# A change to a kernel

A Trainium2 kernel in raw Bass. Each change is traced through the code before it is run; then its result is given, and at the end why.

## The inputs

From the reference program:

~~~python
kernel_name = 'mk_perceiver_d2_seqx_r8_67aae6'
~~~

The reference program's inputs, by name, type and shape:

~~~text
x: float32 [1, 64, 128]
ctx_1024: float32 [1, 6272, 128]
mask_SxS2_ik0: int32 [64, 6272]
L0_xattn_W_q: float32 [128, 1024]
L0_xattn_W_k: float32 [128, 1024]
L0_xattn_W_v: float32 [128, 1024]
L0_xattn_W_o: float32 [1024, 128]
L0_attn_qkv: float32 [384, 128]
L0_attn_wo: float32 [128, 128]
L0_ffn_router_w: float32 [8, 128]
L0_ffn_gate_w: float32 [8, 512, 128]
L0_ffn_up_w: float32 [8, 512, 128]
L0_ffn_down_w: float32 [8, 128, 512]
L1_xattn_Wq: float32 [128, 1024]
L1_xattn_Wk: float32 [128, 1024]
L1_xattn_Wv: float32 [128, 1024]
L1_xattn_Wo: float32 [1024, 128]
L1_xattn_bo: float32 [128]
L1_attn_Wq: float32 [128, 128]
L1_attn_Wk: float32 [128, 128]
L1_attn_Wv: float32 [128, 128]
L1_attn_Wb: float32 [128, 4]
L1_attn_conv_w_q: float32 [128, 4]
L1_attn_conv_w_k: float32 [128, 4]
L1_attn_conv_w_v: float32 [128, 4]
L1_attn_fir_short_w: float32 [4, 32, 5]
L1_attn_fir_long_w: float32 [4, 32, 64]
L1_attn_mlp_w1: float32 [144, 128]
L1_attn_mlp_b1: float32 [128]
L1_attn_mlp_w2: float32 [128, 4]
L1_attn_mlp_b2: float32 [4]
L1_attn_logit_temp: float32 [1]
L1_attn_conv_res_logit: float32 [4]
L1_attn_rms_w: float32 [32]
L1_attn_Wo: float32 [128, 128]
L1_ffn_W_in: float32 [128, 512]
L1_ffn_b_in: float32 [512]
L1_ffn_W_out: float32 [512, 128]
L1_ffn_b_out: float32 [128]
~~~

## The kernel

This version passes the check below. Parts that the changes do not touch are left out, as marked.

~~~python
from contextlib import ExitStack
from functools import partial
import numpy as np
import concourse.bass as bass
from concourse import mybir
P = 128
S = 64
D = 128
H = 16
DK = 64
PAIRS = H // 2
NK = 6272
# ... lines 13 to 106 left out
def build(nc, dram):
    with ExitStack() as ctx:
# ... lines 109 to 111 left out
        def sem(name):
            if name not in sems:
                sems[name] = ctx.enter_context(nc.semaphore(name))
            return sems[name]
# ... lines 116 to 191 left out
        sm = probs[:, 0, 0:8 * S].rearrange("p (h t) -> p h t", h=8)
        sm2 = probs[:, 1, 0:8 * S].rearrange("p (h t) -> p h t", h=8)
        smx = sb("smx", [P, 8])
        ssum = sb("ssum", [P, 8])
# ... lines 196 to 487 left out
        def flash_dve(dve, L, aside={}):
            base = L * STEPS
            def maximum(n):
# ... lines 491 to 503 left out
                else:
                    added = zero[:].broadcast_to([P, CK])
# ... lines 506 to 534 left out
            def invert(r):
                dve.wait_ge(sem("den_added"), base + (CH - 1) * RT + r + 1)
                dve.reciprocal(rden[:, r:r + 1], den[:, r:r + 1]).then_inc(sem("den_inverted"), 1)
# ... lines 538 to 561 left out
        def channel_scales_dve(dve, seq):
# ... lines 563 to 569 left out
            seq(dve.reciprocal(ch_scale[:], whole))
# ... lines 571 to 598 left out
        def descale_dve(dve, seq, L, kappa):
            seq(dve.reciprocal(descale[:, L:L + 1], kappa))
# ... lines 601 to 816 left out
        def turn_u_pe(pe, L, tiles):
            for r in tiles:
                pe.wait_ge(sem("u_scaled"), L * RT + r + 1)
                bank = 0 if r == RT - 1 else 4 + r // 4
                col = 0 if r == RT - 1 else r % 4 * P
                ins = pe.transpose(ps[:, bank, col:col + P], U[:, r, :], ident)
            ins.then_inc(sem("u_turned"), 1)
        def turn_u_dve(dve, L):
            dve.wait_ge(sem("u_turned"), 3 * L + 3)
            dve.wait_ge(sem("ch_back"), 2)
            dve.tensor_scalar(UT[:, RT - 1, :], ps[:, 0, 0:P], u_back[:], None,
                              ALU.mult).then_inc(sem("ut_last"), 1)
        def turn_u_act(act, L):
            def scale(r):
                act.wait_ge(sem("den_inverted"), L * RT + r + 1)
                act.wait_ge(sem("u_added"), L * STEPS + (CH - 1) * RT + r + 1)
                act.activation(U[:, r, :], U[:, r, :], ACT.Copy, scale=rden[:, r:r + 1]).then_inc(sem("u_scaled"), 1)
            def copy(half, a, b):
                act.wait_ge(sem("u_turned"), 3 * L + half + 1)
                act.activation(UT[:, a:b, :].rearrange("p r c -> p (r c)"), ps[:, 4 + half, 0:(b - a) * P], ACT.Copy,
                               scale=u_back[:]).then_inc(sem("ut_copied"), 1)
            for r in range(RT - 2):
                scale(r)
            act.wait_ge(sem("ch_back"), 2)
            copy(0, 0, 4)
            scale(RT - 2)
            scale(RT - 1)
            copy(1, 4, RT - 1)
        @block.tensor
        def _(pe):
            pe.wait_ge(sem("cleared"), 2)
            keep_busy(pe, 10)
            loaded(pe, "cst")
            norm_pe(pe, 0)
            loaded(pe, "in0")
            pe.wait_ge(sem("ln_xnT"), 1)
            fold_q_pe(pe, 0, xnT)
            keep_busy(pe, 11)
            flash_pe(pe, 0)
            turn_u_pe(pe, 0, range(4, RT - 1))
            loaded(pe, "out0")
            project_pe(pe, 0, 0)
            loaded(pe, "par")
            pe.wait_ge(sem("y_added"), 1)
            pe.matmul(ps[:, 6, 0:D], C("pairs"), xn[:], start=True, stop=True).then_inc(sem("y_paired"), 1)
            loaded(pe, "in1")
            fold_weights_pe(pe, 0)
            norm_pe(pe, 1)
            pe.wait_ge(sem("ln_xnT"), 2)
            loaded(pe, "small_attn")
            pe.matmul(ps[:, 2, 0:2 * D], xnT[:], a_w[:, 0:2 * D], start=True, stop=True)
            pe.matmul(ps[:, 3, 0:D], xnT[:], a_w[:, 2 * D:3 * D], start=True, stop=True).then_inc(sem("a_given"), 1)
            fold_weights_pe(pe, 1)
            pe.wait_ge(sem("a_made"), A_MADE["rotated"])
            pe.transpose(ps[:, 6, 0:P], qk[:, 0:D], ident)
            pe.transpose(ps[:, 6, P:2 * P], qk[:, D:2 * D], ident).then_inc(sem("a_given"), 1)
            stay_warm(pe, 7, 3)
            pe.wait_ge(sem("a_made"), A_MADE["kexp"])
            pe.wait_ge(sem("w_qk_ready"), 4)
            for half in range(2):
                for hh in range(2):
                    dims = slice((2 * hh + half) * DD, (2 * hh + half + 1) * DD)
                    ins = pe.matmul(ps[hh * S:(hh + 1) * S, 3 + half, 0:4 * S], aqT[dims, 0:S], kexp[dims, :, :],
                                    start=True, stop=True)
# ... lines 881 to 887 stand in the diff
                                       ident)
                ins.then_inc(sem("a_given"), 1)
            for half in range(2):
                pe.wait_ge(sem("a_pcopied"), half + 1)
                for q in (half, 2 + half):
                    for r in range(2):
                        pr = 2 * q + r
                        hh, j = pr // 4, pr % 4
                        ins = pe.matmul(ps[q * DD:(q + 1) * DD, 5, 0:S], vblk[:, pr, :, :].rearrange("p r c -> p (r c)"),
                                        PT[:, j, hh * S:(hh + 1) * S], start=(r == 0), stop=(r == 1))
            ins.then_inc(sem("a_given"), 1)
            pe.wait_ge(sem("a_made"), A_MADE["oT"])
            pe.matmul(ps[:, 5, 128:256], oT[:].rearrange("p a s -> p (a s)"), a_w[:, 3 * D:4 * D],
                      start=True, stop=True).then_inc(sem("a_given"), 1)
            norm_pe(pe, 2)
            pe.wait_ge(sem("ln_xnT"), 3)
            loaded(pe, "par", "experts")
            pe.matmul(ps[:, 0, 0:EXPERTS], xnT[:], W("router"), start=True, stop=True).then_inc(sem("m_logits"), 1)
            def gate_up(e):
                if e >= 4:
                    pe.wait_ge(sem("m_h"), e - 3)
                for i, w in enumerate((gateT, upT)):
                    for f in range(FT):
                        for side in range(2):
                            at = (e * FT + f) * P + side * S
                            col = (i * FT + f) * S
                            ins = pe.matmul(ps[side * S:(side + 1) * S, GATE_BANKS[e % 4], col:col + S],
                                            w[:, at:at + S], xnT[:, 0:S], start=True, stop=True)
                ins.then_inc(sem("m_up"), 1)
            def down(pair):
                pe.wait_ge(sem("m_h"), 2 * pair + 2)
                for f in range(FT):
                    for side in range(2):
                        e = 2 * pair + side
                        ins = pe.matmul(ps[side * S:(side + 1) * S, DOWN_BANKS[pair], 0:D], hT[:, e % 4, f, :],
                                        downT[:, e * FT + f, :], start=(f == 0), stop=(f == FT - 1))
                ins.then_inc(sem("m_down"), 1)
            pe.wait_ge(sem("squares"), 3)
            pe.matmul(ps[:, 1, 2 * D:2 * D + 3], C("ones"), squares[:, 2:5], start=True, stop=True)
            for e in range(4):
                gate_up(e)
            pe.wait_ge(sem("m_chosen"), 1)
            pe.matmul(ps[:, 1, 0:2 * EXPERTS], C("ones", slice(0, S)), rt16[0:S, :], start=True,
                      stop=True).then_inc(sem("m_counts"), 1)
            for pair in range(2):
                down(pair)
                gate_up(4 + 2 * pair)
                gate_up(5 + 2 * pair)
            down(2)
            down(3)
            stay_warm(pe, 4, 1)
            pe.wait_ge(sem("m_summed"), 1)
            pe.matmul(ps[:, 3, 0:D], C("pairs"), xn[:], start=True, stop=True).then_inc(sem("m_paired"), 1)
            norm_pe(pe, 3)
            pe.wait_ge(sem("ln_xnT"), 4)
            flash_pe(pe, 1)
            turn_u_pe(pe, 1, range(4, RT - 1))
            loaded(pe, "out1")
            project_pe(pe, 1, 1)
            stay_warm(pe, 6, 1)
            pe.wait_ge(sem("o1_ready"), 1)
            pe.matmul(ps[:, 7, 0:S], o1, C("pairs")[:, 0:S], start=True, stop=True).then_inc(sem("o1_turned"), 1)
            stay_warm(pe, 6, 2)
            pe.wait_ge(sem("o1T_ready"), 1)
            fold_q_pe(pe, 2, o1T)
            stay_warm(pe, 6, 1)
            pe.wait_ge(sem("g_copied"), G_COPIED[2])
            for half in range(2):
                if half:
                    pe.wait_ge(sem("g_upper"), 5)
                for k in range(RT // 2):
                    for side in range(2):
                        rows = slice(side * S, (side + 1) * S)
                        ins = pe.matmul(ps[rows, 3 - half, k * S:(k + 1) * S], GT[:, half * RT // 2 + k, rows], o1T,
                                        start=True, stop=True)
                ins.then_inc(sem("b_scores"), 1)
            pe.wait_ge(sem("f_wq"), 2)
            for f in range(FT):
                ins = pe.transpose(ps[:, 5, f * P:(f + 1) * P], wqi[:, f, :], ident)
# ... lines 967 to 973 stand in the diff
                                       sm[:, 2 * j:2 * j + 2, :].rearrange("p a t -> p (a t)"), ident)
                ins.then_inc(sem("b_pturned"), 1)
            for half in range(2):
                pe.wait_ge(sem("b_pcopied"), half + 1)
                for a in range(2):
                    rows = slice(a * S, (a + 1) * S)
                    pe.matmul(ps[:, 2 * half + a, 0:2 * P], xn[rows, :],
                              PT[rows, 2 * half:2 * half + 2, :].rearrange("p j c -> p (j c)"), start=True,
                              stop=True).then_inc(sem("b_u"), 1)
            project_pe(pe, 1, 2)
            norm_pe(pe, 4)
            pe.wait_ge(sem("ln_xnT"), 5)
            pe.wait_ge(sem("d_convw"), 1)
            def conv(i, bank, col):
                for k in range(TAPS):
                    for side in range(2):
                        rows = slice(side * S, (side + 1) * S)
                        ins = pe.matmul(ps[rows, bank, col:col + S], conv_w[:, i, k, rows], xpad[:, k + 1:k + 1 + S],
                                        start=(k == 0), stop=(k == TAPS - 1))
                return ins
            def conv_twice(i, bank):
                for side in range(2):
                    channels = slice(side * S, (side + 1) * S)
                    for k in range(TAPS):
                        for later in range(2):
                            at = side ^ later
                            ins = pe.matmul(ps[at * S:(at + 1) * S, bank, side * (S + 1):(side + 1) * (S + 1)],
                                            conv_w[:, i, k, channels], xpad[:, k + later:k + later + S + 1],
                                            start=(k == 0), stop=(k == TAPS - 1))
                return ins
            def fir(first, last):
                for k in range(first, last):
                    for side in range(2):
                        rows = slice(side * S, (side + 1) * S)
                        ins = pe.matmul(ps[rows, 7, 0:S], vpad[:, side, 2 * k:2 * k + S], fir_long[:, k, side, :],
                                        start=(k == 0), stop=(k == FIR_L // 2 - 1))
                return ins
            def by_head(bank, left, right):
                for h in range(DH):
                    dims, side = slice(h * DD, (h + 1) * DD), h // 2
                    ins = pe.matmul(ps[side * S:(side + 1) * S, bank + h % 2, 0:S], left[dims, :], right[dims, :],
                                    start=True, stop=True)
                return ins
            def hop_y(level):
                for a in range(2):
                    for side in range(2):
                        rows = slice(side * S, (side + 1) * S)
                        ins = pe.matmul(ps[rows, 1, a * S:(a + 1) * S], X[rows, a, DD:], LT[rows, level, a, :],
                                        start=True, stop=True)
                ins.then_inc(sem("d_hop"), 1)
            def hop_x(level, right, width):
                for a in range(2):
                    for side in range(2):
                        rows = slice(side * S, (side + 1) * S)
                        ins = pe.matmul(ps[rows, 0, a * width:(a + 1) * width], LT[rows, level, a, :],
                                        right[rows, a, 0:width], start=True, stop=True)
                return ins
            conv(0, 0, 0)
            conv(1, 0, S).then_inc(sem("d_given"), 1)
            for side in range(2):
                rows = slice(side * S, (side + 1) * S)
                pe.matmul(ps[rows, 1, 3 * S:4 * S], W("wb")[:, rows], xnow, start=True, stop=True)
            conv_twice(2, 1).then_inc(sem("d_given"), 1)
            pe.matmul(ps[:, 2, 0:2 * S], C("ones", slice(0, 1)), C("tiny", slice(0, 1)).broadcast_to([1, 2 * S]),
                      start=True, stop=False)
# ... lines 1039 to 1087 left out
            pe.matmul(ps[:, 4, 0:DH * S], d_w[:, 4 * D:5 * D], xnow.unsqueeze(1).broadcast_to([P, DH, S]),
# ... lines 1089 to 1099 left out
            pe.matmul(ps[:, 5, 0:8], C("ones", slice(0, 1)), W("b2", slice(0, 1)).unsqueeze(1).broadcast_to([1, 2, 4]),
# ... lines 1101 to 1119 left out
            for i, rows in enumerate((tokens, slice(0, P))):
                n = rows.stop
                pe.wait_ge(sem("f_amx"), i + 1)
                pe.matmul(ps[:, 1 + i, 0:n], amx[rows, :].broadcast_to([n, P]), C("ident", rows)[:, 0:n], start=True,
# ... lines 1124 to 1141 left out
                    ins = pe.matmul(ps[half, 0, 0:S], wqo[:, f, half], hid[:, f, :], start=False, stop=(f == FT - 1))
            ins.then_inc(sem("f_y"), 1)
        @block.gpsimd
        def _(pool):
            steps = [0]
            def pseq(ins):
                steps[0] += 1
                ins.then_inc(sem("pool_step"), 1)
                pool.wait_ge(sem("pool_step"), steps[0])
            pool.memset(vblk[:], 0.0).then_inc(sem("vblk_cleared"), 1)
            pool.memset(alpha[:, 0:RT], 0.0)
            pool.memset(den[:], 0.0).then_inc(sem("cleared"), 1)
            pool.memset(U[:], 0.0).then_inc(sem("cleared"), 1)
            pool.memset(pows[:], -0.5)
            pool.memset(negmax[:, 0:RT], 3e38).then_inc(sem("cleared"), 1)
            pool.memset(ch_amax[:, CH + 1:CH + 2], 1e-20)
            pool.memset(zero[:], 0.0).then_inc(sem("zeroed"), 1)
            pool.memset(xpad[:], 0.0).then_inc(sem("pads"), 1)
            pool.memset(vpad[:], 0.0).then_inc(sem("pads"), 1)
            pool.wait_ge(sem("cleared"), 3)
            norm_pool(pool, 0)
            def mask(c):
                pool.wait_ge(sem(f"ld_mask{c}"), 16)
                pool.tensor_scalar(maskb[:, c * CK:(c + 1) * CK], mask_raw(c), 0.0, MASKED, ALU.is_equal,
                                   ALU.mult).then_inc(sem("mask_ready"), 1)
            def ctxT_upper(c):
                raw = ctxT_raw[:, c * CK:(c + 1) * CK]
                pseq(pool.tensor_tensor(raw, raw, ch_scale[:].broadcast_to([P, CK]), ALU.mult))
                pseq(pool.tensor_copy(ctxT_parts[:, 2 * c * CK:(2 * c + 1) * CK], raw))
            def ctxT_lower(c):
                pool.tensor_tensor(ctxT_parts[:, (2 * c + 1) * CK:(2 * c + 2) * CK], ctxT_raw[:, c * CK:(c + 1) * CK],
                                   ctxT_parts[:, 2 * c * CK:(2 * c + 1) * CK], ALU.subtract).then_inc(
                    sem("ctxT_ready"), 1)
            pool.wait_ge(sem("ld_mask0"), 16)
            part = slice(0, MASK_PART)
            pool.tensor_scalar(maskb[:, part], mask_raw(0)[:, part], 0.0, MASKED, ALU.is_equal, ALU.mult)
            bound_pool(pool, 0)
            part = slice(MASK_PART, CK)
            pool.tensor_scalar(maskb[:, part], mask_raw(0)[:, part], 0.0, MASKED, ALU.is_equal,
                               ALU.mult).then_inc(sem("mask_ready"), 1)
            pool.wait_ge(sem("ctxT_ready"), 1)
            ctxT_upper(1)
            ctxT_lower(1)
            for n in range(STEPS):
                if not on_pe(0, n) and not on_vector(0, n):
                    lower(pool, 0, n)
                if n == 0:
                    mask(1)
                c, part = 2 + (n - POOL_FROM) // 6, (n - POOL_FROM) % 6
                if n >= POOL_FROM and c < CH:
                    if part == 0:
                        ctxT_upper(c)
                    if part == 2:
                        ctxT_lower(c)
                    if part == 4:
                        mask(c)
            def quantise_weights(k, stage):
                w, q = ((win, wqi), (wout, wqo))[k]
                up, back = (wsc[:, m, k * FT:(k + 1) * FT].unsqueeze(2).broadcast_to([P, FT, D]) for m in range(2))
                if stage == 0:
                    pool.wait_ge(sem("f_scales"), 1)
                    pseq(pool.tensor_tensor(q, w[:], up, ALU.mult))
                elif stage == 1:
                    pseq(pool.tensor_scalar(q, q, ROUND, ROUND, ALU.add, ALU.subtract))
                elif stage == 2:
# ... lines 1207 to 1220 stand in the diff
                    for n in range(STEPS):
                        if not on_pe(1, n) and not on_vector(1, n):
                            lower(pool, 1, n)
                        if 12 <= n < 44 and n % 4 == 0:
                            quantise_weights((n - 12) // 16, (n - 12) // 4 % 4)
                        if n == 30:
                            loaded(pool, "par")
                            pool.tensor_copy(LT.rearrange("p l a t -> p (l a) t"),
                                             C("pairs")[:, 0:S].unsqueeze(1).broadcast_to([P, 2 * LEVELS, S])).then_inc(
                                sem("d_lt_ident"), 1)
                    loaded(pool, "delta", "conv")
                    pool.wait_ge(sem("o1T_ready"), 1)
                    pool.tensor_tensor(conv_w, conv_w, d_w[:, 0:3 * D].rearrange("p (i d) -> p i d", i=3).unsqueeze(
                        2).broadcast_to([P, 3, TAPS, D]), ALU.mult).then_inc(sem("d_convw"), 1)
            pool.wait_ge(sem("d_msq"), 1)
            pool.tensor_tensor(orn[:], oms[:], pows[:], ALU.pow).then_inc(sem("d_mrn"), 1)
            norm_pool(pool, 5)
        @block.scalar
        def _(act):
            steps = [0]
            def seq(ins):
                steps[0] += 1
                ins.then_inc(sem("act_step"), 1)
                act.wait_ge(sem("act_step"), steps[0])
            act.dma_start(wq[:], dram["wq0"]).then_inc(sem("ld_in0"), 16)
            act.dma_start(wkT[:], dram["wkT0"]).then_inc(sem("ld_wkT0"), 16)
            fold_q_act(act, 0)
            act.wait_ge(sem("cleared"), 3)
            flash_act(act, 0)
            turn_u_act(act, 0)
            project_act(act, 0)
            fold_weights_act(act)
            act.wait_ge(sem("w_qk_ready"), 4)
            seq(act.activation(scrap[:, 0:PAIRS * D], wq[:], ACT.Square, accum_out=squares[:, 3:4]))
            act.activation(scrap[:, 0:PAIRS * D], wkT[:].rearrange("p j d -> p (j d)"), ACT.Square,
                           accum_out=squares[:, 4:5]).then_inc(sem("squares"), 1)
            for half in range(2):
                act.wait_ge(sem("a_max"), half + 1)
                for k in range(4):
                    r = 4 * half + k
                    ins = act.activation(sm[:, r, :], sm2[:, r, :], ACT.Exp, bias=smx[:, r:r + 1])
                ins.then_inc(sem("a_exp"), 1)
            for half in range(2):
                act.wait_ge(sem("a_given"), A_GIVEN["pturned"] + half)
                act.copy(PT[:, 2 * half:2 * half + 2, :].rearrange("p j c -> p (j c)"),
                         ps[:, half, 0:2 * P]).then_inc(sem("a_pcopied"), 1)
            loaded(act, "par")
            seq(act.activation(tmpp[:, 0:1], W("temp"), ACT.Abs))
            seq(act.activation(tmpp[:, 1:2], tmpp[:, 0:1], ACT.Exp, scale=-1.0))
            act.activation(tmpp[:, 2:3], tmpp[:, 1:2], ACT.Ln, bias=1.0).then_inc(sem("d_ln"), 1)
            act.wait_ge(sem("m_nlog"), 1)
            act.activation(eprob[:], ps[:, 0, 0:EXPERTS], ACT.Exp, bias=nlog[:]).then_inc(sem("m_exp"), 1)
            for e in range(EXPERTS):
                act.wait_ge(sem("m_up"), e + 1)
                if e >= 4:
                    act.wait_ge(sem("m_h"), e - 3)
                act.activation(sg[:, e % 4, :], ps[:, GATE_BANKS[e % 4], 0:FT * S], ACT.Silu).then_inc(sem("m_silu"), 1)
            act.activation(sres[:, 1, :], W("res"), ACT.Exp, scale=-1.0).then_inc(sem("d_early"), 1)
            loaded(act, "delta")
            act.activation(w1s[:], w1s[:], ACT.Copy, scale=C("w1scale", slice(0, 16))).then_inc(sem("d_early"), 1)
            fold_q_act(act, 1)
            flash_act(act, 1)
            turn_u_act(act, 1)
            project_act(act, 1)
            fold_q_act(act, 2)
            for half in range(2):
                act.wait_ge(sem("b_max"), half + 1)
                for k in range(RT // 2):
                    r = half * RT // 2 + k
                    ins = act.activation(sm[:, r, :], ps[:, 3 - half, k * S:(k + 1) * S], ACT.Exp, bias=smx[:, r:r + 1])
                ins.then_inc(sem("b_exp"), 1)
            for half in range(2):
                act.wait_ge(sem("b_pturned"), half + 1)
                act.copy(PT[:, 2 * half:2 * half + 2, :].rearrange("p j c -> p (j c)"),
                         ps[:, 4 + 3 * half, 0:2 * P]).then_inc(sem("b_pcopied"), 1)
            for half in range(2):
                act.wait_ge(sem("b_u"), 2 * half + 2)
                act.copy(*context_half(half, 1)).then_inc(sem("ut_last"), 1)
            project_act(act, 2)
            act.activation(spare[:], C("tiny"), ACT.Silu)
            act.wait_ge(sem("d_given"), D_GIVEN["qk"])
            act.activation(qkc.rearrange("p a t -> p (a t)"), ps[:, 0, 0:2 * S], ACT.Silu).then_inc(sem("d_act"), 1)
# ... lines 1303 to 1337 left out
        def _(dve):
            steps = [0]
            def seq(ins):
                steps[0] += 1
                ins.then_inc(sem("dve_step"), 1)
                dve.wait_ge(sem("dve_step"), steps[0])
            loaded(dve, "x")
            norm_dve(dve, seq, 0)
            fold_q_dve(dve, seq, 0)
            dve.wait_ge(sem("cleared"), 3)
            flash_dve(dve, 0, {1: partial(g_lower_dve, dve, 0, slice(4 * P, 8 * P), 5)})
            turn_u_dve(dve, 0)
            project_dve(dve, 0)
            loaded(dve, "ffn")
            for i, w in enumerate((win, wout)):
                ins = dve.tensor_reduce(wamx[:, i * FT:(i + 1) * FT], w[:], AX, ALU.max, apply_absolute_value=True)
            seq(ins)
            loaded(dve, "par")
            dve.wait_ge(sem("y_ready"), 1)
            dve.scalar_tensor_tensor(xn[:], x[:], 0.5, ps[:, 3, 0:D], ALU.mult, ALU.add).then_inc(sem("y_added"), 1)
            dve.wait_ge(sem("y_paired"), 1)
            paired = ps[:, 6, 0:D]
            seq(dve.bn_stats(stats6[:], paired))
            seq(dve.bn_aggr(mv[:], stats6[:]))
            dve.tensor_scalar(veps[:], mv[:, 1:2], LN_EPS, None, ALU.add).then_inc(sem("ln_var"), 1)
            dve.tensor_scalar(xn[:], paired, mv[:, 0:1], None, ALU.subtract).then_inc(sem("ln_xn"), 1)
            seq(dve.tensor_copy(x[:], paired))
            dve.wait_ge(sem("ln_turned"), 2)
            dve.tensor_copy(xnT[:], ps[:, 7, 0:P]).then_inc(sem("ln_xnT"), 1)
            dve.wait_ge(sem("ln_rstd"), 2)
            seq(dve.tensor_scalar(half_r[:], C("half"), rstd[:], None, ALU.mult))
            dve.wait_ge(sem("a_given"), A_GIVEN["qkv"])
            heads = ps[:, 2, 0:2 * D].rearrange("p (h d) -> p h d", d=AD)
            r1, r2 = rot1.rearrange("p (h d) -> p h d", d=AD), rot2.rearrange("p (h d) -> p h d", d=AD)
            hd = AD // 2
            dve.scalar_tensor_tensor(r1, heads, rstd[:], C("cos").unsqueeze(1).broadcast_to([P, 2 * AH, AD]), ALU.mult,
                                     ALU.mult)
            dve.scalar_tensor_tensor(r2[:, :, 0:hd], heads[:, :, hd:AD], rstd[:],
                                     C("sin")[:, 0:hd].unsqueeze(1).broadcast_to([P, 2 * AH, hd]), ALU.mult, ALU.mult)
            seq(dve.scalar_tensor_tensor(r2[:, :, hd:AD], heads[:, :, 0:hd], rstd[:],
                                         C("sin")[:, hd:AD].unsqueeze(1).broadcast_to([P, 2 * AH, hd]), ALU.mult,
                                         ALU.mult))
            dve.tensor_tensor(qk, rot1, rot2, ALU.add).then_inc(sem("a_made"), 1)
            dve.wait_ge(sem("vblk_cleared"), 1)
            for r in range(2):
                ins = dve.tensor_tensor(vblk[:, r::2, r, :].rearrange("p q (a d) -> p q a d", a=2),
                                        ps[:, 3, 0:D].rearrange("p (q r a d) -> p q r a d", q=4, r=2, a=2)[:, :, r],
                                        half_r[:].unsqueeze(1).unsqueeze(3).broadcast_to([P, 4, 2, AD]), ALU.mult)
            seq(ins)
            dve.wait_ge(sem("a_given"), A_GIVEN["turned"])
            dve.tensor_copy(aqT, ps[:, 6, 0:P])
            dve.tensor_tensor(kexp, ps[:, 6, P:P + S].unsqueeze(1).broadcast_to([P, DH, S]),
                              C("head8").unsqueeze(2).broadcast_to([P, DH, S]), ALU.mult).then_inc(sem("a_made"), 1)
            def normalise(exp_name, name):
                dve.wait_ge(sem(exp_name), 1)
                seq(dve.tensor_reduce(ssum[:], sm, AX, ALU.add))
                seq(dve.reciprocal(smx[:], ssum[:]))
                dve.tensor_tensor(sm, sm, smx[:].unsqueeze(2).broadcast_to([P, 8, S]),
                                  ALU.mult).then_inc(sem(name), 1)
            for half in range(2):
                rs = slice(4 * half, 4 * half + 4)
                dve.wait_ge(sem("a_given"), A_GIVEN["scores"] + half)
                sc = ps[:, 3 + half, 0:4 * S].rearrange("p (h t) -> p h t", h=4)
                seq(dve.scalar_tensor_tensor(sm[:, rs, :], sc, 0.0, C("later").unsqueeze(1).broadcast_to([P, 4, S]),
                                             ALU.is_equal, ALU.max))
                seq(dve.scalar_tensor_tensor(sm2[:, rs, :], sm[:, rs, :], NEVER, sc, ALU.mult, ALU.add))
                dve.tensor_reduce(smx[:, rs], sm2[:, rs, :], AX, ALU.max, negate=True).then_inc(sem("a_max"), 1)
            for half in range(2):
# ... lines 1406 to 1414 stand in the diff
            dve.reciprocal(wsc[:, 1, :], wsc[:, 0, :]).then_inc(sem("f_scales"), 1)
            dve.wait_ge(sem("a_given"), A_GIVEN["out"])
            dve.tensor_copy(oT[:], ps[:, 5, 0:S].unsqueeze(1).broadcast_to([P, 2, S])).then_inc(sem("a_made"), 1)
            dve.wait_ge(sem("a_given"), A_GIVEN["y"])
            seq(dve.tensor_tensor(x[:], x[:], ps[:, 5, 128:256], ALU.add))
            norm_dve(dve, seq, 2)
            dve.wait_ge(sem("m_logits"), 1)
            dve.tensor_reduce(nlog[:], ps[:, 0, 0:EXPERTS], AX, ALU.max, negate=True).then_inc(sem("m_nlog"), 1)
            dve.wait_ge(sem("m_exp"), 1)
            seq(dve.max(top8[:], eprob[:]))
            seq(dve.max_index(topi[:], top8[:], eprob[:]))
            seq(dve.tensor_copy(topf[:], topi[:]))
            for k in range(2):
                dve.tensor_scalar(chosen[:, k, :], C("iota8"), topf[:, k:k + 1], None, ALU.is_equal)
                seq(dve.tensor_scalar(share[:, k, :], C("iota8"), topf[:, k:k + 1], top8[:, k:k + 1],
                                      ALU.is_equal, ALU.mult))
            dve.tensor_tensor(rt16[:, 0:EXPERTS], chosen[:, 0, :], chosen[:, 1, :], ALU.add)
            seq(dve.tensor_tensor(pairsum[:, 0:1], top8[:, 0:1], top8[:, 1:2], ALU.add))
            dve.tensor_tensor(share[:, 2, :], share[:, 0, :], share[:, 1, :], ALU.add)
            seq(dve.reciprocal(pairsum[:, 1:2], pairsum[:, 0:1]))
            dve.tensor_scalar(rt16[:, EXPERTS:], share[:, 2, :], pairsum[:, 1:2], None,
                              ALU.mult).then_inc(sem("m_chosen"), 1)
            def hidden(e):
                dve.wait_ge(sem("m_up"), e + 1)
                dve.wait_ge(sem("m_silu"), e + 1)
                if e >= 4:
                    dve.wait_ge(sem("m_down"), (e - 4) // 2 + 1)
                dve.tensor_tensor(hT[:, e % 4, :, :].rearrange("p f s -> p (f s)"), sg[:, e % 4, :],
                                  ps[:, GATE_BANKS[e % 4], FT * S:2 * FT * S], ALU.mult).then_inc(sem("m_h"), 1)
            def add_pair(pair):
                dve.wait_ge(sem("m_down"), pair + 1)
                return dve.scalar_tensor_tensor(xn[:], ps[:, DOWN_BANKS[pair], 0:D], pair_coef[:, 1, pair:pair + 1],
                                                xn[:], ALU.mult, ALU.add)
            hidden(0)
            hidden(1)
            dve.wait_ge(sem("m_counts"), 1)
            seq(dve.tensor_scalar(meanw[:], ps[:, 1, 0:EXPERTS], 1.0, None, ALU.max))
            seq(dve.reciprocal(coef[:], meanw[:]))
            seq(dve.tensor_tensor(meanw[:], coef[:], ps[:, 1, EXPERTS:2 * EXPERTS], ALU.mult))
            seq(dve.tensor_tensor(coef[:], meanw[:], rt16[:, 0:EXPERTS], ALU.mult))
            sides = coef[:].rearrange("p (j a) -> p a j", a=2)
            hidden(2)
            hidden(3)
            seq(dve.tensor_scalar(pair_coef[:, 0, :], sides[:, 0, :], C("half")[:, 0:1], None, ALU.mult))
            seq(dve.scalar_tensor_tensor(pair_coef[:, 1, :], sides[:, 1, :], C("half")[:, 1:2], pair_coef[:, 0, :],
                                         ALU.mult, ALU.add))
            bound_dve(dve, seq, 1, ps[:, 1, 2 * D:2 * D + 3])
            seq(dve.tensor_scalar(xn[:], x[:], 0.5, None, ALU.mult))
            hidden(4)
            hidden(5)
            seq(add_pair(0))
            seq(add_pair(1))
            hidden(6)
            hidden(7)
            seq(add_pair(2))
            add_pair(3).then_inc(sem("m_summed"), 1)
            dve.wait_ge(sem("m_paired"), 1)
            seq(dve.tensor_copy(x[:], ps[:, 3, 0:D]))
            norm_dve(dve, seq, 3)
            fold_q_dve(dve, seq, 1)
            def keep_o1():
                seq(dve.tensor_tensor(o1, xn[:], W("bo"), ALU.add))
                seq(dve.tensor_scalar(o1, o1, 0.5, None, ALU.mult))
                seq(dve.tensor_tensor(x[:], x[:], W("bo"), ALU.add))
            def residual_gate():
                dve.wait_ge(sem("d_early"), D_EARLY["res"])
                seq(dve.tensor_scalar(sres[:, 1, :], sres[:, 1, :], 1.0, None, ALU.add))
                seq(dve.reciprocal(sres[:, 2, :], sres[:, 1, :]))
            def temperature():
                dve.wait_ge(sem("d_ln"), 1)
                seq(dve.scalar_tensor_tensor(tmpp[:, 3:4], W("temp"), 0.0, tmpp[:, 2:3], ALU.max, ALU.add))
                seq(dve.tensor_scalar(tmpp[:, 3:4], tmpp[:, 3:4], 1e-6, None, ALU.add))
                seq(dve.reciprocal(rtemp[:], tmpp[:, 3:4]))
            dve.wait_ge(sem("cleared"), 5)
            dve.wait_ge(sem("zeroed"), 1)
            flash_dve(dve, 1, {1: partial(g_lower_dve, dve, 1, slice(4 * P, 8 * P), 5), 14: keep_o1, 20: residual_gate,
                               22: temperature})
            project_dve(dve, 1)
            turn_u_dve(dve, 1)
            dve.wait_ge(sem("y_ready"), 2)
            dve.tensor_tensor(o1, o1, ps[:, 3, 0:D], ALU.add).then_inc(sem("o1_ready"), 1)
            dve.wait_ge(sem("o1_turned"), 1)
            dve.tensor_copy(o1T, ps[:, 7, 0:S]).then_inc(sem("o1T_ready"), 1)
            fold_q_dve(dve, seq, 2)
            for half in range(2):
                dve.wait_ge(sem("b_scores"), half + 1)
                dve.tensor_reduce(smx[:, 4 * half:4 * half + 4],
                                  ps[:, 3 - half, 0:4 * S].rearrange("p (h t) -> p h t", h=4), AX, ALU.max,
                                  negate=True).then_inc(sem("b_max"), 1)
            for half in range(2):
# ... lines 1505 to 1513 stand in the diff
            project_dve(dve, 2)
            dve.wait_ge(sem("f_wturned"), 1)
            dve.tensor_copy(winq.rearrange("p f c -> p (f c)"), ps[:, 5, :]).then_inc(sem("f_wcopied"), 1)
            dve.wait_ge(sem("y_ready"), 3)
            seq(dve.tensor_tensor(x[0:S, :], x[0:S, :], ps[0:S, 3, 0:D], ALU.add))
            dve.wait_ge(sem("pads"), 2)
            norm_dve(dve, seq, 4)
            dve.wait_ge(sem("d_act"), D_ACT["qk"])
            dve.tensor_tensor(sq, qkc.rearrange("p a t -> p (a t)"), qkc.rearrange("p a t -> p (a t)"),
                              ALU.mult).then_inc(sem("d_dve"), 1)
            dve.wait_ge(sem("d_act"), D_ACT["tanh"])
            seq(dve.tensor_scalar(beta, tb, 0.5, 0.5, ALU.mult, ALU.add))
            dve.scalar_tensor_tensor(kbneg, qkc[:, 1, :], -1.0, beta, ALU.mult, ALU.mult).then_inc(sem("d_dve"), 1)
            dve.wait_ge(sem("d_given"), D_GIVEN["norm"])
            seq(dve.reciprocal(rn[:, 1, :], ps[:, 2, S:2 * S]))
            dve.tensor_tensor(qkh[:, 1, :], qkc[:, 1, :], rn[:, 1, :], ALU.mult).then_inc(sem("d_dve"), 1)
            dve.wait_ge(sem("d_act"), D_ACT["v"])
            dve.tensor_tensor(R[0:S, :], vpad[0:S, 0, FIR_L - 1:], beta[0:S, :], ALU.mult)
            seq(dve.tensor_tensor(R[S:P, :], vpad[S:P, 1, FIR_L - 1:], beta[S:P, :], ALU.mult))
            dve.wait_ge(sem("d_act"), D_ACT["root"])
            dve.tensor_tensor(R, R, root[:, 1, :], ALU.mult).then_inc(sem("d_dve"), 1)
            loaded(dve, "conv")
            dve.wait_ge(sem("d_lt_ident"), 1)
            def pair(level, given):
                mask = levels[:, level, :].bitcast(I32).unsqueeze(1).broadcast_to([P, 2, S])
                dve.copy_predicated(LT[:, level, :, :], mask, given).then_inc(sem("d_lt"), 1)
            def hop(level):
                dve.wait_ge(sem("d_hop"), 2 * level - 1)
                pair(level, ps[:, 1, 0:2 * S].rearrange("p (a t) -> p a t", a=2))
            def stat(b, k):
                return st[:, :, b, k].rearrange("p h b -> p b h")
            def heads_of(t, b):
                return t[:, b, :].rearrange("p b (h d) -> p b h d", h=2)
            def sums(b):
                seq(dve.tensor_reduce(stat(b, 0), heads_of(br, b), AX, ALU.add))
                dve.tensor_reduce(stat(b, 2), heads_of(br, b), AX, ALU.add, apply_absolute_value=True)
            def center(b):
                for one in range(b.start, b.stop):
                    c, g = (t[:, one, :].rearrange("p (h d) -> p h d", h=2) for t in (cen, br))
                    total = st[:, :, one, 0].unsqueeze(2).broadcast_to([P, 2, DD])
                    ins = dve.scalar_tensor_tensor(c, total, -1.0 / DD, g, ALU.mult, ALU.add)
                seq(ins)
                seq(dve.tensor_tensor(cen[:, b, :], cen[:, b, :], cen[:, b, :], ALU.mult))
            def square_sums(b, i):
                dve.wait_ge(sem("d_squares"), i)
                dve.tensor_reduce(stat(b, 3), heads_of(sqs, b), AX, ALU.add).then_inc(sem("d_l2"), 1)
            def variance(b):
                return dve.tensor_reduce(stat(b, 1), heads_of(cen, b), AX, ALU.add)
            near, far = slice(0, 2), slice(2, 4)
            dve.wait_ge(sem("d_given"), D_GIVEN["a"])
            pair(0, ps[:, 3:5, 0:S])
            hop(1)
            seq(dve.reciprocal(rn[:, 0, :], root[:, 0, :]))
            dve.tensor_tensor(qkh[:, 0, :], qkc[:, 0, :], rn[:, 0, :], ALU.mult).then_inc(sem("d_dve"), 1)
            hop(2)
            dve.wait_ge(sem("d_given"), D_GIVEN["b"])
            dve.tensor_tensor(Bm, ps[:, 3:5, 0:S], C("upto").unsqueeze(1).broadcast_to([P, 2, S]),
                              ALU.mult).then_inc(sem("d_dve"), 1)
            dve.wait_ge(sem("d_given"), D_GIVEN["short"])
            dve.tensor_copy(br[:, near, :], ps[:, 6, 0:2 * S].rearrange("p (b c) -> p b c", b=2)).then_inc(
                sem("d_brcopied"), 1)
            dve.wait_ge(sem("d_brcopied"), 1)
            hop(3)
            sums(near)
# ... lines 1578 to 1600 left out
            dve.tensor_tensor(gsm, logits, gmx[:, 0, :].unsqueeze(2).broadcast_to([P, 2, 4]),
# ... lines 1602 to 1604 left out
            seq(dve.reciprocal(gmx[:, 1, :], gmx[:, 0, :]))
            seq(dve.scalar_tensor_tensor(gsm, gsm, 1.0 - 2.0 * FLOOR,
                                         gmx[:, 1, :].unsqueeze(2).broadcast_to([P, 2, 4]), ALU.mult, ALU.mult))
            seq(dve.tensor_tensor(gsm, gsm, gadd, ALU.add))
            seq(dve.tensor_tensor(prod.rearrange("p b (h d) -> p b h d", h=2),
                                  br.rearrange("p b (h d) -> p b h d", h=2),
                                  gsm.rearrange("p h b -> p b h").unsqueeze(3).broadcast_to([P, 4, 2, DD]),
# ... lines 1612 to 1619 left out
            dve.tensor_tensor(om.rearrange("p (h d) -> p h d", h=2), om.rearrange("p (h d) -> p h d", h=2),
                              orn[:].unsqueeze(2).broadcast_to([P, 2, DD]), ALU.mult).then_inc(sem("d_mixed"), 1)
# ... lines 1622 to 1626 left out
            def quantise(i, amax_of, src, dst, name):
# ... lines 1628 to 1633 left out
                seq(dve.reciprocal(qs[:, 1:2], qs[:, 0:1]))
# ... lines 1635 to 1643 left out
def kernel(**inputs):
# ... lines 1645 to 1647 left out
    def rows(name, width):
        return np.broadcast_to(a[name].reshape(1, width), (P, width))
# ... lines 1650 to 1672 left out
    arrays = {
# ... lines 1674 to 1683 left out
        "conv": np.broadcast_to(conv, (P, conv.shape[1])),
# ... lines 1685 to 1708 left out
~~~

## The check

Each version is built for the chip and then run in the instruction-level simulator with its race detector on. The run must end, and the outputs must be finite and agree with the reference within bounds. A version can fail by a data race, a semaphore race, a deadlock, NaN or inf, wrong values, a read of memory that it has not written, or a refusal by the build. The simulator fills memory that was never written with NaN and refuses most reads of bytes that still belong to an earlier tile. The race detector takes semaphore waits and drains, with what follows from them, as order. Queue order serves between TensorE's matmuls and transposes, except in the row-tile case below; on another engine it does not order a compute instruction's write after an earlier compute instruction's read, whatever the distance. It also counts as data races, when nothing orders them, two engines on one PSUM bank and 32-partition quadrant, reads included; two matmuls from different row tiles of one tiling mode into one bank and quadrant; and two Pool instructions in which different Q7 cores both read or both write the same 16 partitions, the cores being counted from each operand's start partition. A wait on an engine's compute instruction covers its earlier compute instructions. Most reads of SBUF or PSUM bytes last written under another tensor's name are refused, padding included.

## Change 1, to the kernel above

~~~diff
--- before.py
+++ after.py
@@ -881,7 +881,7 @@
                 ins.then_inc(sem("a_given"), 1)
             stay_warm(pe, 7, 14)
             for half in range(2):
-                pe.wait_ge(sem("a_probs"), half + 1)
+                pe.wait_ge(sem("second_probs" if half else "first_probs"), 1)
                 for k in range(2):
                     j = 2 * half + k
                     ins = pe.transpose(ps[:, half, k * P:(k + 1) * P], sm[:, 2 * j:2 * j + 2, :].rearrange("p a t -> p (a t)"),
@@ -967,7 +967,7 @@
             ins.then_inc(sem("f_wturned"), 1)
             stay_warm(pe, 6, 6)
             for half in range(2):
-                pe.wait_ge(sem("b_probs"), half + 1)
+                pe.wait_ge(sem("second_probs" if half else "first_probs"), 2)
                 for k in range(2):
                     j = 2 * half + k
                     ins = pe.transpose(ps[:, 4 + 3 * half, k * P:(k + 1) * P],
@@ -1207,14 +1207,21 @@
                     pseq(pool.tensor_scalar(q, q, -128.0, 127.0, ALU.max, ALU.min))
                 else:
                     pool.tensor_tensor(q, q, back, ALU.mult).then_inc(sem("f_wq"), 1)
+            def first_probs(k):
+                pool.wait_ge(sem("first_inverted"), k)
+                pool.tensor_tensor(sm[:, 0:4, :], sm[:, 0:4, :], ssum[:, 0:4].unsqueeze(2).broadcast_to([P, 4, S]),
+                                   ALU.mult).then_inc(sem("first_probs"), 1)
             for i in range(1, 5):
                 if i == 2:
                     pool.wait_ge(sem("u_turned"), 3)
                     pool.wait_ge(sem("a_max"), 2)
+                    first_probs(1)
                     pool.memset(den[:], 0.0).then_inc(sem("cleared"), 1)
                     pool.memset(U[:], 0.0).then_inc(sem("cleared"), 1)
                 if i == 3:
                     bound_pool(pool, 1)
+                if i == 4:
+                    first_probs(2)
                 norm_pool(pool, i)
                 if i == 3:
                     pool.wait_ge(sem("m_down"), EXPERTS // 2)
@@ -1406,9 +1413,12 @@
                 rs = slice(4 * half, 4 * half + 4)
                 dve.wait_ge(sem("a_exp"), half + 1)
                 seq(dve.tensor_reduce(ssum[:, rs], sm[:, rs, :], AX, ALU.add))
-                seq(dve.reciprocal(ssum[:, rs], ssum[:, rs]))
-                dve.tensor_tensor(sm[:, rs, :], sm[:, rs, :], ssum[:, rs].unsqueeze(2).broadcast_to([P, 4, S]),
-                                  ALU.mult).then_inc(sem("a_probs"), 1)
+                if half == 0:
+                    dve.reciprocal(ssum[:, rs], ssum[:, rs]).then_inc(sem("first_inverted"), 1)
+                else:
+                    seq(dve.reciprocal(ssum[:, rs], ssum[:, rs]))
+                    dve.tensor_tensor(sm[:, rs, :], sm[:, rs, :], ssum[:, rs].unsqueeze(2).broadcast_to([P, 4, S]),
+                                      ALU.mult).then_inc(sem("second_probs"), 1)
             seq(dve.tensor_scalar(wamx[:], wamx[:], 1e-8, None, ALU.max))
             seq(dve.reciprocal(wsc[:, 0, :], wamx[:]))
             seq(dve.tensor_scalar(wsc[:, 0, :], wsc[:, 0, :], 127.0, None, ALU.mult))
@@ -1505,9 +1515,12 @@
                 rs = slice(4 * half, 4 * half + 4)
                 dve.wait_ge(sem("b_exp"), half + 1)
                 seq(dve.tensor_reduce(ssum[:, rs], sm[:, rs, :], AX, ALU.add))
-                seq(dve.reciprocal(ssum[:, rs], ssum[:, rs]))
-                dve.tensor_tensor(sm[:, rs, :], sm[:, rs, :], ssum[:, rs].unsqueeze(2).broadcast_to([P, 4, S]),
-                                  ALU.mult).then_inc(sem("b_probs"), 1)
+                if half == 0:
+                    dve.reciprocal(ssum[:, rs], ssum[:, rs]).then_inc(sem("first_inverted"), 1)
+                else:
+                    seq(dve.reciprocal(ssum[:, rs], ssum[:, rs]))
+                    dve.tensor_tensor(sm[:, rs, :], sm[:, rs, :], ssum[:, rs].unsqueeze(2).broadcast_to([P, 4, S]),
+                                      ALU.mult).then_inc(sem("second_probs"), 1)
             for half in range(2):
                 dve.wait_ge(sem("b_u"), 2 * half + 1)
                 dve.tensor_copy(*context_half(half, 0)).then_inc(sem("ut_copied"), 1)
~~~

### Trace

**Step 1. The hunks.**
- PE, self-attention transposes: the wait on `a_probs` (1, 2) becomes `first_probs` >= 1 for half 0 and `second_probs` >= 1 for half 1. Reads `sm`, writes banks 0 and 1.
- PE, cross-attention transposes: `b_probs` (1, 2) becomes `first_probs` >= 2 and `second_probs` >= 2. Banks 4 and 7.
- Pool: `first_probs(k)` is added. It waits for `first_inverted` >= k, multiplies `sm[:, 0:4, :]` in place by `ssum[:, 0:4]`, and increments `first_probs`. Called at i == 2 before the `den` and `U` memsets, and at i == 4 before `norm_pool(pool, 4)`.
- DVE, both softmax loops: half 0 ends with a reciprocal that increments `first_inverted`; half 1 keeps its multiply and increments `second_probs`.

**Step 2. Values met by the PE waits.** Is each count reached, and by one source?
- `first_probs` is incremented by Pool in call 1 and call 2: values 1, 2. PE waits for 1, then 2.
- `second_probs` is incremented by DVE at half 1 of loop a and of loop b: 1, 2. PE waits for 1, then 2.
- `first_inverted` is incremented by DVE at half 0 of each loop: 1, 2. Pool waits for 1, then 2.

Each semaphore has one incrementing engine. Could the second increment of `first_inverted` arrive while Pool still waits for 1? DVE stands at `dve.wait_ge(sem("cleared"), 5)` before flash 1. Increments 4 and 5 are the memsets after `first_probs(1)` in the Pool stream, so the wait for 1 is over by then. The second increment of `second_probs` comes after a chain through `a_given`, which PE gives only past its own wait for `second_probs` >= 1.

**Step 3. Deadlock, first call.** Pool at i == 2 has passed `norm_pool(pool, 1)`, `u_turned` >= 3 and `a_max` >= 2. It then needs `first_inverted` 1, which follows `a_exp` 1, which ACT gives after `a_max` 1. The DVE lines from `a_max` to the reciprocal wait only for `a_exp` and for DVE's own steps. ACT's exponentials wait only for `a_max`. Neither needs a later Pool instruction. Pool then multiplies, PE transposes half 0, and DVE reaches `norm_dve(dve, seq, 2)` after `a_given`. `norm_pool(pool, 2)` follows the call on Pool, in the right order. The later `cleared` increments are needed only for flash 1, so nothing in this chain is circular.

**Step 4. Deadlock, second call.** Before it, Pool runs the i == 3 body: `m_down` >= 4, all steps, `o1T_ready`, then the `conv_w` product. `first_inverted` 2 needs `b_exp` 1, and DVE reaches its loop only after both `b_max`, so `b_scores` 2 is needed too. PE gets there through `g_copied` and `g_upper` >= 5; the bodies of `fold_q_*` are left out, but the printed Pool stream has no fold call to supply them. PE also waits for `f_wq` >= 2 before the transposes. Running the quantiser: n = 12, 16, 20, 24 are stages 0 to 3 of k = 0, and n = 28, 32, 36, 40 those of k = 1. Both increments, at n = 24 and 40, precede the call. `d_convw` is also incremented before it. `norm_pool(pool, 4)` answers `norm_dve(dve, seq, 4)`, which DVE issues only after `b_u` and `y_ready` 3, hence after the transposes. The queue order matches the dependency order.

**Step 5. Read after write into Pool.** `sm[:, 0:4]` was last written by ACT's Exp, r = 0 to 3. DVE waited for `a_exp` 1, reduced under `seq`, then issued the reciprocal. Pool's wait on the reciprocal's increment covers the reduce and, through DVE's wait, ACT's writes. In loop b the same holds with `b_exp` 1. `ssum[:, 0:4]` is written by the very instruction that increments. Both names hold written bytes, since `sm` is a view of `probs`.

**Step 6. The DVE reciprocal without `seq`.** Its next DVE neighbour is the half 1 reduce, reading `sm[:, 4:8]` and writing `ssum[:, 4:8]`. Columns 0 to 3 and 4 to 7 are disjoint. No DVE instruction of the loop reads the inverted first four. The half 1 product takes `ssum[:, 4:8]`, whose reciprocal keeps its `seq`. The missing self-wait guards nothing.

**Step 7. Pool in parallel with ACT and DVE.** During Pool's product, ACT may write `sm[:, 4:8]` and DVE may rewrite those same columns. Pool touches columns 0 to 3 only. ACT's inputs in phase a are `sm2` and `smx`, other bytes. In phase b it reads PSUM and `smx`. No overlap appears.

**Step 8. Writes after Pool's accesses.** Does DVE's `ssum[:, 0:4]` reduce in loop b follow Pool's read in call 1? DVE passed `cleared` >= 5, incremented by Pool instructions after that read, and a wait covers earlier ones. Flash 1 rewrites `probs`; ACT earlier waited for `A_GIVEN["pturned"]`, given by PE after `first_probs` 1, so Pool's product is behind it. After call 2, ACT's `b_pturned` wait and DVE's `b_u` wait both descend from PE's `first_probs` >= 2. Any reuse of these bytes in the delta phase by ACT or DVE is therefore ordered.

**Step 9. Pool against its own flash accesses.** Queue order does not cover a Pool write after an earlier Pool read. `lower(pool, ...)` is left out and may read `probs`. DVE writes `sm` in phase a, and ACT writes those columns in both phases, before Pool does; those orderings are untouched by the diff, and Pool inherits them through `first_inverted`. Any order that made those writes legal against `lower` also precedes the new write. The operands start at partition 0, so each Q7 core stays on its own 16 partitions.

**Step 10. PE's lost DVE order.** Half 0 formerly got its order straight from DVE. Now it goes PE, Pool, DVE reciprocal, reaching all DVE work but the removed product. Bank 0 and bank 4 writes in the transposes lose no PSUM reader by this: the removed product read only SBUF. Half 1 keeps a direct DVE increment.

**Step 11. Legality.** The operands are SBUF, shape [128, 4, 64], with a broadcast last dim. Pool already runs a `tensor_tensor` with a broadcast in `quantise_weights` and in `ctxT_upper`. The transposes of `sm` go into the same PSUM tensor as the fp32 results, and the Trainium skill's PSUM page says a transpose writes the input dtype uncast, which points to fp32 here; the declaration is left out. The product is the same arithmetic, so values stay. Pool touches no PSUM. Semaphores grow by one net name; the total is not printed.

**Step 12. Weighing.** No fault was found. The riskiest new access is Pool's in-place write of `sm[:, 0:4, :]`, closed before it by `pool.wait_ge(sem("first_inverted"), k)` and after it by PE's `first_probs` waits. For reuse of `ssum`, the closing line is `dve.wait_ge(sem("cleared"), 5)`. What remains is a hidden wait on the old names or a hidden `fold_q` dependence on Pool, neither suggested by the printed lines. The forecast is that the version passes.

Verdict before the run: it passes the check (chance of passing: 90 in 100).

### Result

The version passed the check. It also gave the right result on a Trainium2 chip.

## Why change 1 passed

A near version deadlocked:

~~~text
DeadlockException: Deadlock detected!
simulate(): machine quiescent with 46 timeline(s) still parked — deadlock:
  core 0 I-380: parked on SemWait { wait: SyncWait { sync_type: semaphore, id: 139, ant_name: Some("result"), wait_mode: sem_ge_imm, wait_value: Some(1), wait_reg: None }, receive_overhead_ns: 0 }
  core 0 I-4496: parked on SemWait { wait: SyncWait { sync_type: semaphore, id: 176, ant_name: Some("first_probs"), wait_mode: sem_ge_imm, wait_value: Some(2), wait_reg: None }, receive_overhead_ns: 29 }
[cut]
~~~

From that version to this one:

~~~diff
--- before.py
+++ after.py
@@ -1221,4 +1221,6 @@
                 if i == 3:
                     bound_pool(pool, 1)
+                if i == 4:
+                    first_probs(2)
                 norm_pool(pool, i)
                 if i == 3:
@@ -1238,5 +1240,4 @@
                     pool.tensor_tensor(conv_w, conv_w, d_w[:, 0:3 * D].rearrange("p (i d) -> p i d", i=3).unsqueeze(
                         2).broadcast_to([P, 3, TAPS, D]), ALU.mult).then_inc(sem("d_convw"), 1)
-            first_probs(2)
             pool.wait_ge(sem("d_msq"), 1)
             pool.tensor_tensor(orn[:], oms[:], pows[:], ALU.pow).then_inc(sem("d_mrn"), 1)
~~~

The easiest place to break is where the second Pool product stands in Pool's in-order stream. This version has `if i == 4:` and `first_probs(2)` directly before `norm_pool(pool, i)`. The code forces that order.

PE waits for `first_probs` >= 2 before the cross-attention transposes. Those feed `b_pturned`, `b_pcopied`, `b_u` and `project_pe(pe, 1, 2)`. DVE reaches `norm_dve(dve, seq, 4)` only after `b_u` and `y_ready` >= 3. `norm_pool(pool, 4)` is the Pool half of that norm; its body is left out, but it can hardly finish before DVE reaches its half.

The near version puts `first_probs(2)` after the loop, hence after `norm_pool(pool, 4)`. Pool then waits for a norm that needs the transposes, and the transposes wait for Pool. The message fits: I-4496, likely PE's wait, is parked on `first_probs` with value 2, and I-380 on `result`, likely the wait for the end.

In this version everything Pool needs before the call comes without it: `o1T_ready` precedes `fold_q_pe(pe, 2, o1T)`, and `first_inverted` >= 2 needs `b_exp`, which needs only scores and maxima. Both `f_wq` increments, at n = 24 and n = 40, also precede the call.

The trace in hindsight. The forecast was right. Step 4 decided it: it placed the call before `norm_pool(pool, 4)` and noted that DVE issues its half "only after `b_u` and `y_ready` 3, hence after the transposes". That is the cycle of the near version. The recounts hold: `cleared` reaches 3 and then 5, `f_wq` rises at n = 24 and 40, and semaphore names grow by one net. Step 4 rested on the left-out bodies of `norm_pool` and `fold_q_*`, step 8 on those of flash 1 and the delta phase, step 9 on that of `lower`, and step 11 on the unseen PSUM declaration and semaphore total. The pass settles these doubts for the check, and the correct run on the chip settles that the build accepts the operands.

To carry over. When a product on a critical chain moves to another engine's in-order stream, place it before any wait in that stream whose increment depends on the product. Follow the consumer's wait forward to the next handshake that the receiving engine answers.
